# Pre-norm transformer block: layer norm, softmax attention, gated feed-forward

A Trainium2 kernel in Tile, and a series of changes to it. Each change is traced through the code, then its result is given.

The kernel handles two batches of 1024 tokens: layer norm and PE transposes give `xnT`, and matmuls project queries, keys and values, which go to the DRAM tiles `dq` and `dv`. Queries and keys are split into high and low F32R parts, so one 128-row contraction per head adds the four products of 32 dimensions. `scores` fills a ring of `RING` tiles tagged `p`; column maxima pass through `maximum` and the DRAM tile `d2`, after which `less_maximum`, `exponential` and `values` apply the softmax weights, with a ones half in `vones` giving the denominators that `prep_ctx` divides by. The feed-forward part uses weight sums that `weight_sum_steps` stores in `dws`. `Emitter` fixes the emission order by a cost clock, tokens and delayed closures, and tracked dependencies with pool slots supply the waits between engines.

## The inputs

The reference program's inputs, by name, type and shape:

~~~text
L0_attn_x: float32 [2, 1024, 1024]
L0_attn_attn_qkvw: float32 [1024, 3072]
L0_attn_attn_qkvb: float32 [3072]
L0_attn_attn_ow: float32 [1024, 1024]
L0_attn_attn_ob: float32 [1024]
L0_ffn_W_gate: float32 [2752, 1024]
L0_ffn_W_up: float32 [2752, 1024]
L0_ffn_W_down: float32 [1024, 2752]
~~~

## The kernel

This version passes the check below.

~~~python
import math
from contextlib import ExitStack
import concourse.bass as bass
import concourse.tile as tile
from concourse import mybir
from concourse._compat import with_exitstack
from concourse.masks import make_identity
F32 = mybir.dt.float32
F32R = mybir.dt.float32r
AF = mybir.ActivationFunctionType
ALU = mybir.AluOpType
AX = mybir.AxisListType
P = 128
HEADS = 32
HD = 32
NH = 512
EPS = 1e-5
PART = 4
DRAM = bass.MemoryType.DRAM
class Steps:
    def __init__(self):
        self.items = []
    def add(self, fn, cost=0.0, needs=None, gives=None, beat=False):
        self.items.append((fn, cost, needs, gives, beat))
    def slack(self, cost):
        self.add(lambda: None, cost)
    @property
    def cost(self):
        return sum(i[1] for i in self.items)
class Emitter:
    def __init__(self):
        self.done = set()
        self.clock = 0.0
        self.put_off = []
    def later(self, delay, fn, gives=None):
        self.put_off.append((self.clock + delay, len(self.put_off), fn, gives))
    def settle(self, everything=False):
        while True:
            due = [p for p in self.put_off if p is not None and (everything or p[0] <= self.clock)]
            if not due:
                return
            first = min(due, key=lambda p: p[:2])
            self.put_off[self.put_off.index(first)] = None
            first[2]()
            if first[3] is not None:
                self.done.add(first[3])
    def run(self, fill, paced=None, side=()):
        paced = Steps() if paced is None else paced
        left = fill.cost + paced.cost
        beats = sum(i[4] for i in paced.items)
        due = self.clock
        def ready(q):
            return q.items and (q.items[0][2] is None or q.items[0][2] in self.done)
        while fill.items or paced.items:
            q = next((q for q in side if ready(q)), None)
            if q is None:
                go = ready(paced)
                if go and paced.items[0][4] and self.clock < due and ready(fill):
                    go = False
                q = paced if go else fill if ready(fill) else None
            if q is None:
                waiting = [p for p in self.put_off if p is not None]
                assert waiting, ("the steps wait for each other", fill.items[:1], paced.items[:1])
                self.clock = min(p[0] for p in waiting)
                self.settle()
                continue
            fn, cost, needs, gives, beat = q.items.pop(0)
            if beat:
                each = left / beats
                due = max(due, self.clock - each) + each
                beats -= 1
            fn()
            self.clock += cost
            if q is fill or q is paced:
                left -= cost
            if gives is not None:
                self.done.add(gives)
            self.settle()
def merged(main, side):
    out, m, n = Steps(), len(main.items), len(side.items)
    for i, step in enumerate(main.items):
        out.items.append(step)
        out.items.extend(side.items[i * n // m : (i + 1) * n // m])
    return out
class Stream:
    def __init__(self, bufs):
        self.bufs, self.loads, self.at = bufs, [], 0
    def next(self):
        if self.at < len(self.loads):
            self.at += 1
            self.loads[self.at - 1]()
    def begin(self):
        for _ in range(self.bufs):
            self.next()
@with_exitstack
def preln_block_kernel(
    ctx: ExitStack,
    tc: tile.TileContext,
    x: bass.AP,
    w_qk: bass.AP,
    w_v: bass.AP,
    b_qk: bass.AP,
    b_v: bass.AP,
    w_o: bass.AP,
    b_o: bass.AP,
    w_gu: bass.AP,
    w_gu_tail: bass.AP,
    w_dn: bass.AP,
    out: bass.AP,
):
    nc = tc.nc
    B, S, H = x.shape
    G = w_qk.shape[0]
    KC = H // P
    NT = S // P
    NS = S // NH
    NHF = H // NH
    TB = NH // P
    NFULL = w_gu.shape[0]
    F = w_dn.shape[0]
    FT = F - NFULL * P
    assert 2 * FT == P
    HPG = P // HD
    SCALE = 1.0 / math.sqrt(HD)
    MM4, MM1 = 855.0, 230.0
    QTR = 4
    LAG = 2
    RUN = 4
    RING = NT + LAG + RUN + 2
    const = ctx.enter_context(tc.tile_pool(name="const", bufs=1))
    lin = ctx.enter_context(tc.tile_pool(name="lin", bufs=1))
    att = ctx.enter_context(tc.tile_pool(name="att", bufs=1))
    dram = ctx.enter_context(tc.tile_pool(name="dram", bufs=1, space=DRAM))
    psum = ctx.enter_context(tc.tile_pool(name="psum", bufs=1, space=bass.MemoryType.PSUM))
    def ltile(shape, tag, bufs, name, dt=F32):
        return lin.tile(shape, dt, tag=tag, bufs=bufs, name=name)
    def T(name):
        return ltile([P, KC, NH], "T", 2, name)
    def D(name):
        return ltile([P, NH], "D", 10, name)
    def Hs(name):
        return ltile([P, 4, NH], "H", 2, name)
    def M(name):
        return ltile([P, KC // 2, P], "M", 9, name)
    def X(name):
        return ltile([P, H], "X", 5, name)
    def Sm(name, dt=F32):
        return ltile([P, NH], *(("S", 5) if dt == F32 else ("Sr", 3)), name, dt)
    def Pt(name):
        return att.tile([P, S], F32, tag="p", bufs=RING, name=name)
    def lps(name, shape=(P, NH)):
        return psum.tile(list(shape), F32, tag="lin", bufs=3, name=name)
    def small(shape, tag, bufs, name):
        return const.tile(shape, F32, tag=tag, bufs=bufs, name=name)
    ident = const.tile([P, P], F32, tag="ident", name="ident")
    make_identity(nc, ident)
    eps_t = const.tile([P, 1], F32, tag="eps", name="eps_t")
    nc.vector.memset(eps_t, EPS)
    bqk_t = const.tile([P, 2 * G], F32, tag="bqk", name="bqk_t")
    def dtile(shape, name):
        return dram.tile(shape, F32, tag=name, name=name)
    dq = {
        (b, g, w): dtile([P, 2, S], f"dq{b}_{g}_{w}")
        for b in range(B)
        for g in range(G)
        for w in range(2)
    }
    dv = {(b, hf): dtile([S, NH], f"dv{b}_{hf}") for b in range(B) for hf in range(NHF)}
    dctx = {(b, i): dtile([H // QTR, S], f"dctx{b}_{i}") for b in range(B) for i in range(QTR)}
    dsum = {(b, i): dtile([HEADS // QTR, S], f"dsum{b}_{i}") for b in range(B) for i in range(QTR)}
    drec = {(b, i): dtile([HEADS // QTR, S], f"drec{b}_{i}") for b in range(B) for i in range(QTR)}
    dws = [dtile([P, 4, NH], f"dws{c}") for c in range(NFULL)]
    em = Emitter()
    wst = Stream(9)
    dst = Stream(10)
    def layernorm(src, dst_, name, on_act=False):
        st = small([P, NHF, nc.vector.BN_STATS_DIM], "st", 3, f"st_{name}")
        for i in range(NHF):
            nc.vector.bn_stats(st[:, i, :], src[:, i * NH : (i + 1) * NH])
        mv = small([P, nc.vector.BN_AGGR_DIM], "mv", 3, f"mv_{name}")
        nc.vector.bn_aggr(mv, st.rearrange("p a b -> p (a b)"))
        sd = small([P, 1], "sd", 3, f"sd_{name}")
        nc.scalar.activation(sd, mv[:, 1:2], AF.Sqrt, bias=eps_t, scale=1.0)
        rstd = small([P, 1], "rstd", 3, f"rstd_{name}")
        nc.vector.reciprocal(rstd, sd)
        if on_act:
            shift = small([P, 1], "shift", 3, f"shift_{name}")
            nc.vector.tensor_scalar(shift, mv[:, 0:1], rstd, -1.0, ALU.mult, ALU.mult)
            nc.scalar.activation(dst_, src, AF.Identity, bias=shift, scale=rstd)
        else:
            nc.vector.tensor_scalar(dst_, src, mv[:, 0:1], rstd, ALU.subtract, ALU.mult)
    def transpose_steps(q, dstT, src, t, name):
        def go(hf):
            pt = lps(f"pt_{name}_{hf}", (P, 4, P))
            for i in range(4):
                kc = hf * 4 + i
                nc.tensor.transpose(pt[:, i, :], src()[:, kc * P : (kc + 1) * P], ident)
            d = dstT()[:, hf * 4 : hf * 4 + 4, t * P : (t + 1) * P]
            if hf % 2 == 0:
                nc.vector.tensor_copy(d, pt)
            else:
                nc.scalar.copy(d, pt)
        for hf in range(KC // 4):
            q.add(lambda hf=hf: go(hf), 860.0)
    xnT = {}
    def ln1(b):
        tiles = {}
        def load(t):
            tiles[t] = X(f"x_{b}_{t}")
            nc.sync.dma_start(tiles[t], x[b, t * P : (t + 1) * P, :])
        def norm(t):
            layernorm(tiles[t], tiles[t], f"a{b}_{t}", on_act=True)
        def alloc(s):
            xnT[b, s] = T(f"xnT_{b}_{s}")
        def turn(q, u):
            if u % TB == 0:
                q.add(lambda: alloc(u // TB))
            transpose_steps(
                q, lambda: xnT[b, u // TB], lambda: tiles[u], u % TB, f"a{b}_{u}"
            )
        return load, norm, turn
    wqk = {}
    def plan_wqk(b, g):
        def load(w, hk):
            t = M(f"wqk_{b}_{g}_{w}_{hk}")
            nc.sync.dma_start(t, w_qk[g][:, w, hk * KC // 2 : (hk + 1) * KC // 2, :])
            wqk[b, g, w, hk] = t
        for w in range(2):
            for hk in range(2):
                wst.loads.append(lambda w=w, hk=hk: load(w, hk))
    qk_ps = {}
    def qk_steps(q, b, g, halves=None):
        halves = range(NS) if halves is None else halves
        if 0 in halves:
            plan_wqk(b, g)
        def store(w, s, hl, part):
            rows = dq[b, g, w][:, hl, s * NH : (s + 1) * NH]
            nc.sync.dma_start(rows, part.bitcast(F32))
        def project(w, s, kc):
            if kc == 0:
                qk_ps[w, s] = lps(f"pq_{b}_{g}_{w}_{s}")
            ps = qk_ps[w, s]
            hk, k = divmod(kc, KC // 2)
            nc.tensor.matmul(
                ps,
                wqk[b, g, w, hk][:, k, :],
                xnT[b, s][:, kc, :],
                start=(kc == 0),
                stop=(kc == KC - 1),
            )
            if s == NS - 1 and k == KC // 2 - 1:
                wst.next()
            if kc < KC - 1:
                return
            bias = bqk_t[:, w * G + g : w * G + g + 1]
            full = Sm(f"qf_{b}_{g}_{w}_{s}")
            nc.scalar.activation(
                full, ps, AF.Identity, bias=bias, scale=SCALE if w == 0 else 1.0
            )
            hi = Sm(f"hi_{b}_{g}_{w}_{s}", F32R)
            nc.gpsimd.tensor_copy(hi, full)
            lo = Sm(f"lo_{b}_{g}_{w}_{s}", F32R)
            nc.gpsimd.tensor_tensor(lo, full, hi.bitcast(F32), ALU.subtract)
            last = w == 1 and s == NS - 1
            em.later(4000.0, lambda: store(w, s, 0, hi))
            em.later(5500.0, lambda: store(w, s, 1, lo), ("qk", b, g) if last else None)
        for s in halves:
            for w in range(2):
                for kc in range(KC):
                    last = w == 1 and s == NS - 1 and kc == KC - 1
                    q.add(
                        lambda w=w, s=s, kc=kc: project(w, s, kc),
                        MM4,
                        gives=("proj", b, g) if last else None,
                    )
    vst = {}
    def v_steps(q, b, hf, tiles=None):
        tiles = range(NT) if tiles is None else tiles
        st = vst.setdefault((b, hf), {"w": {}})
        cols = slice(hf * NH, (hf + 1) * NH)
        def load_w(kc):
            st["w"][kc] = D(f"wv_{b}_{hf}_{kc}")
            nc.sync.dma_start(st["w"][kc], w_v[:, kc, cols])
        if 0 in tiles:
            for kc in range(KC):
                dst.loads.append(lambda kc=kc: load_w(kc))
        def load_b():
            st["b"] = Sm(f"bv_{b}_{hf}")
            nc.sync.dma_start(st["b"], b_v[cols].partition_broadcast(P))
        def store(t, vv):
            nc.sync.dma_start(dv[b, hf][t * P : (t + 1) * P, :], vv)
        def project(t, kc):
            if kc == 0:
                st["ps"] = lps(f"pvv_{b}_{hf}_{t}")
            nc.tensor.matmul(
                st["ps"],
                xnT[b, t // TB][:, kc, (t % TB) * P : (t % TB + 1) * P],
                st["w"][kc],
                start=(kc == 0),
                stop=(kc == KC - 1),
            )
            if t == NT - 1:
                dst.next()
            if kc < KC - 1:
                return
            vv = Sm(f"vv_{b}_{hf}_{t}")
            nc.vector.tensor_tensor(vv, st["ps"], st["b"], ALU.add)
            last = t == NT - 1
            em.later(3000.0, lambda: store(t, vv), ("v", b, hf) if last else None)
        if 0 in tiles:
            q.add(load_b)
        for t in tiles:
            for kc in range(KC):
                q.add(lambda t=t, kc=kc: project(t, kc), MM4)
    vones = [const.tile([P, NT, 2, HD], F32, tag=f"vones{i}", name=f"vones{i}") for i in range(3)]
    for t in vones:
        nc.gpsimd.memset(t[:, :, 1, :], 1.0)
    part = const.tile([P, P], F32, tag="part", name="part")
    nc.vector.memset(part, 0.0)
    class Head:
        def __init__(self, b, h):
            self.b, self.h, self.g = b, h, h // HPG
            self.hf = self.g // (G // NHF)
            self.name = f"{b}_{h}"
            self.v = vones[(b * HEADS + h) % 3]
            self.p = {}
        def load(self):
            r = (self.h % HPG) * HD
            self.qk = []
            for w, tag in ((0, "qs"), (1, "ks")):
                t = att.tile([P, S], F32R, tag=tag, bufs=2, name=f"{tag}_{self.name}")
                src = dq[self.b, self.g, w][r : r + HD, :, :]
                if w == 0:
                    twice = bass.AP(src.tensor, src.offset, [[S, 2 * HD], [0, 2], [1, S]])
                    nc.sync.dma_start(t.bitcast(F32), twice)
                else:
                    for c in range(2):
                        part = src[:, c, :]
                        twice = bass.AP(part.tensor, part.offset, [part.ap[0], [0, 2], part.ap[1]])
                        nc.sync.dma_start(t[c::2, :].bitcast(F32), twice)
                self.qk.append(t)
        def load_v(self):
            c = (self.h * HD) % NH
            nc.sync.dma_start(
                self.v[:, :, 0, :],
                dv[self.b, self.hf][:, c : c + HD].rearrange("(c p) n -> p c n", p=P),
            )
        def scores(self, kt):
            q, k = self.qk
            ps = psum.tile([P, S], F32, tag="s", bufs=2, name=f"s_{self.name}_{kt}")
            for s in range(NS):
                nc.tensor.matmul(
                    ps[:, s * NH : (s + 1) * NH],
                    k[:, kt * P : (kt + 1) * P],
                    q[:, s * NH : (s + 1) * NH],
                    start=True,
                    stop=True,
                )
            p = self.p[kt] = Pt(f"p_{self.name}_{kt}")
            nc.scalar.copy(p, ps)
            if kt == 1:
                self.top = att.tile([P, S], F32, tag="top", bufs=1, name=f"top_{self.name}")
                nc.vector.tensor_tensor(self.top, ps, self.p[0], ALU.max)
            elif kt > 1:
                nc.vector.tensor_tensor(self.top, ps, self.top, ALU.max)
            if kt == NT - 1:
                self.maximum()
        def maximum(self):
            n = HD // NS
            self.m = att.tile([P, S], F32, tag="m", bufs=2, name=f"m_{self.name}")
            for s in range(NS):
                cols = slice(s * NH, (s + 1) * NH)
                nc.vector.transpose(self.m[:, cols], self.top[:, cols])
                nc.vector.tensor_reduce(
                    part[:, s * n : (s + 1) * n],
                    self.m[:, cols].rearrange("p (b j) -> p b j", j=HD),
                    AX.X,
                    ALU.max,
                )
            d2 = dram.tile([S], F32, tag="d2", bufs=3, name=f"d2_{self.name}")
            neg = small([HD, HD], "neg", 1, f"neg_{self.name}")
            def turn():
                pt = lps(f"top_{self.name}", (P, P))
                nc.tensor.transpose(pt, part, ident)
                nc.vector.tensor_reduce(
                    neg, pt[:HD, :].rearrange("b (a i) -> b i a", i=HD), AX.X, ALU.max, negate=True
                )
            em.later(5000.0, turn)
            em.later(7000.0, lambda: nc.sync.dma_start(d2.rearrange("(b i) -> b i", i=HD), neg))
            em.later(
                9500.0,
                lambda: nc.sync.dma_start(self.m, d2.partition_broadcast(P)),
                ("max", self.b, self.h),
            )
        def less_maximum(self, kt):
            p = self.p[kt]
            eng = nc.vector if kt % 4 == 3 else nc.gpsimd
            eng.tensor_tensor(p, p, self.m, ALU.add)
        def exponential(self, kt):
            nc.scalar.activation(self.p[kt], self.p[kt], AF.Exp)
        def values(self, kt):
            if kt == 0:
                self.acc = psum.tile([P, NH], F32, tag="acc", bufs=1, name=f"acc_{self.name}")
            for s in range(NS):
                nc.tensor.matmul(
                    self.acc[s * 2 * HD : (s + 1) * 2 * HD, :],
                    self.v[:, kt, :, :].rearrange("p a n -> p (a n)"),
                    self.p[kt][:, s * NH : (s + 1) * NH],
                    start=(kt == 0),
                    stop=(kt == NT - 1),
                )
            if kt == NT - 1:
                self.finish()
        def finish(self):
            part, n = divmod(self.h, HEADS // QTR)
            cs = Sm(f"cs_{self.name}")
            nc.scalar.copy(cs, self.acc)
            def store(s):
                r = 2 * s * HD
                cols = slice(s * NH, (s + 1) * NH)
                nc.sync.dma_start(
                    dctx[self.b, part][n * HD : (n + 1) * HD, cols], cs[r : r + HD, :]
                )
                nc.sync.dma_start(dsum[self.b, part][n : n + 1, cols], cs[r + HD : r + HD + 1, :])
            em.later(2500.0, lambda: store(0))
            em.later(2600.0, lambda: store(1), ("ctx", self.b, self.h))
    def attention_steps(cut):
        heads = [Head(b, h) for b in range(B) for h in range(HEADS)]
        lists = [Steps(), Steps()]
        total = len(heads) * NT
        q = lists[0]
        def load_step(k):
            if k < len(heads):
                q.add(heads[k].load, needs=("qk", heads[k].b, heads[k].g))
        load_step(0)
        for n in range(total + NT + LAG + 2):
            if n == cut:
                q = lists[1]
            k, kt = divmod(n, NT)
            if n < total:
                if kt == 0:
                    load_step(k + 1)
                if n == 0:
                    q.add(lambda: em.later(9000.0, lambda: None, ("first",)))
                    q.add(lambda: None, needs=("first",))
                if kt == 2:
                    q.add(heads[k].load_v, needs=("v", heads[k].b, heads[k].hf))
                q.add(lambda k=k, kt=kt: heads[k].scores(kt), 2 * MM1, beat=True)
            else:
                q.add(lambda: None, beat=True)
            k, kt = divmod(n - NT - LAG, NT)
            if 0 <= k < len(heads):
                needs = ("max", heads[k].b, heads[k].h)
                q.add(lambda k=k, kt=kt: heads[k].less_maximum(kt), needs=needs)
            k, kt = divmod(n - NT - LAG - 1, NT)
            if 0 <= k < len(heads):
                q.add(lambda k=k, kt=kt: heads[k].exponential(kt))
            k, kt = divmod(n - NT - LAG - 2, NT)
            if 0 <= k < len(heads) and kt % RUN == RUN - 1:
                for v in range(kt - RUN + 1, kt + 1):
                    q.add(lambda k=k, v=v: heads[k].values(v), MM4)
        return lists
    ctxT = {}
    def prep_ctx(b):
        def recip(i):
            cols = HEADS // QTR * S // P
            sm = small([P, cols], "sums", 2, f"sums_{b}_{i}")
            flat = lambda d: d.rearrange("h s -> (h s)").rearrange("(p c) -> p c", p=P)
            nc.sync.dma_start(sm, flat(dsum[b, i]))
            rc = small([P, cols], "recs", 2, f"recs_{b}_{i}")
            def go():
                nc.vector.reciprocal(rc, sm)
                nc.sync.dma_start(flat(drec[b, i]), rc)
            em.later(4000.0, go, ("rec", b, i))
        def alloc(blk):
            ctxT[b, blk] = T(f"ctx_{b}_{blk}")
        def load(blk, i):
            cols = slice(blk * NH, (blk + 1) * NH)
            n = KC // QTR
            part = ctxT[b, blk][:, i * n : (i + 1) * n, :]
            nc.sync.dma_start(part, dctx[b, i][:, cols].rearrange("(g p) n -> p g n", p=P))
            for g in range(n):
                rec = Sm(f"rec_{b}_{blk}_{i}_{g}")
                for j in range(HPG):
                    nc.sync.dma_start(
                        rec[j * HD : (j + 1) * HD, :],
                        drec[b, i][g * HPG + j, cols].partition_broadcast(HD),
                    )
                nc.gpsimd.tensor_tensor(part[:, g, :], part[:, g, :], rec, ALU.mult)
            em.later(8000.0, lambda: None, ("prep", b, blk, i))
        per = HEADS // QTR
        recips, loads = Steps(), Steps()
        for i in range(QTR):
            recips.add(lambda i=i: recip(i), needs=("ctx", b, (i + 1) * per - 1))
        for blk in range(NS):
            if blk > 0:
                free = ("gu", b, blk - 1)
            else:
                free = ("half", B - 1) if b == 0 else ("gu", b - 1, NS - 1)
            loads.add(lambda blk=blk: alloc(blk), needs=free)
            for i in range(QTR):
                loads.add(lambda blk=blk, i=i: load(blk, i), needs=("rec", b, i))
        return recips, loads
    def oproj_steps(q, b, blk, st):
        st["w"] = {}
        def load_w(hf, g):
            st["w"][hf, g] = D(f"wo_{b}_{blk}_{hf}_{g}")
            nc.sync.dma_start(st["w"][hf, g], w_o[:, g, hf * NH : (hf + 1) * NH])
        for hf in range(NHF):
            for g in range(G):
                dst.loads.append(lambda hf=hf, g=g: load_w(hf, g))
        def load_b(hf):
            st["bo", hf] = Sm(f"bo_{b}_{blk}_{hf}")
            nc.sync.dma_start(st["bo", hf], b_o[hf * NH : (hf + 1) * NH].partition_broadcast(P))
        def load_x(t):
            u = blk * TB + t
            st["x", t] = X(f"x1_{b}_{u}")
            nc.sync.dma_start(st["x", t], x[b, u * P : (u + 1) * P, :])
            for hf in range(NHF):
                xs = st["x", t][:, hf * NH : (hf + 1) * NH]
                nc.gpsimd.tensor_tensor(xs, xs, st["bo", hf], ALU.add)
        def project(hf, t, g):
            if g == 0:
                st["ps"] = lps(f"po_{b}_{blk}_{hf}_{t}")
            nc.tensor.matmul(
                st["ps"],
                ctxT[b, blk][:, g, t * P : (t + 1) * P],
                st["w"][hf, g],
                start=(g == 0),
                stop=(g == G - 1),
            )
            if t == TB - 1:
                dst.next()
            if g == G - 1:
                xs = st["x", t][:, hf * NH : (hf + 1) * NH]
                nc.vector.tensor_tensor(xs, st["ps"], xs, ALU.add)
        def alloc():
            st["xT"] = T(f"xn2T_{b}_{blk}")
        def turn(t):
            transpose_steps(q, lambda: st["xT"], lambda: st["n", t], t, f"f{b}_{blk}_{t}")
        for hf in range(NHF):
            q.add(lambda hf=hf: load_b(hf))
        for t in range(TB):
            q.add(lambda t=t: load_x(t))
        q.slack(6000.0)
        n = KC // QTR
        for hf in range(NHF):
            for t in range(TB):
                for g in range(G):
                    needs = ("prep", b, blk, g // n) if hf == 0 and t == 0 and g % n == 0 else None
                    q.add(lambda hf=hf, t=t, g=g: project(hf, t, g), MM4, needs=needs)
                if hf == NHF - 1:
                    q.add(lambda t=t: norm2(b, blk, t, st))
                    if t == 2:
                        q.add(alloc)
                    if t > 1:
                        turn(t - 2)
        q.add(lambda: None, gives=("oproj", b, blk))
        return turn
    def norm2(b, blk, t, st):
        if t % 2 == 0:
            st["nn", t // 2] = Hs(f"xn2_{b}_{blk}_{t // 2}").rearrange("p (a c) n -> p a (c n)", a=2)
        st["n", t] = st["nn", t // 2][:, t % 2, :]
        layernorm(st["x", t], st["n", t], f"f{b}_{blk}_{t}")
    chunks = list(range(NFULL + 1))
    parts = [chunks[i : i + PART] for i in range(0, len(chunks), PART)]
    def ffn_steps(q, b, blk, st, turn):
        mats = {}
        def load_m(key, src):
            mats[key] = M("m_" + "_".join(str(k) for k in (b, blk) + key))
            nc.sync.dma_start(mats[key], src)
        hk = KC // 2
        quarter = {
            1: lambda c: w_gu[c][:, 0, :hk, :],
            2: lambda c: w_gu[c][:, 0, hk:, :],
            4: lambda c: w_gu[c][:, 1, hk:, :],
        }
        summed = {5: 0, 6: 1, 7: 2, 3: 3}
        def plan_m(c, n):
            if n in quarter:
                src = quarter[n](c)
            else:
                src = dws[c][:, summed[n], :].rearrange("p (k m) -> p k m", k=hk)
            wst.loads.append(lambda: load_m((c, n), src))
        def load_d(c, hf):
            w = st["wd", c, hf] = D(f"wd_{b}_{blk}_{c}_{hf}")
            r0 = min(c * P, F - P)
            nc.sync.dma_start(w, w_dn[r0 : r0 + P, hf * NH : (hf + 1) * NH])
        for pi in range(len(parts)):
            for hf in range(NHF):
                for c in parts[pi]:
                    dst.loads.append(lambda c=c, hf=hf: load_d(c, hf))
        N2 = NH // 2
        sums = {5: 0, 6: 1, 7: 2, 4: 3}
        def combine(i):
            xT = st["xT"]
            if i == 0:
                flat = T(f"sum_{b}_{blk}").rearrange("p a n -> p (a n)")
                st["B"] = flat.rearrange("p (i k n) -> p i k n", i=4, k=hk)
            b11, b12 = xT[:, :hk, :N2], xT[:, :hk, N2:]
            b21, b22 = xT[:, hk:, :N2], xT[:, hk:, N2:]
            t1, t2, t3, t4 = (st["B"][:, j, :, :] for j in range(4))
            in0, in1, out_, eng = (
                (b12, b11, t1, nc.vector),
                (b22, t1, t2, nc.vector),
                (b22, b12, t3, nc.gpsimd),
                (t2, b21, t4, nc.vector),
            )[i]
            eng.tensor_tensor(out_, in0, in1, ALU.subtract)
        def product(c, n, kc):
            if kc == 0:
                st["ps", n] = lps(f"p{n}_{b}_{blk}_{c}", (P, N2))
                if n == 1:
                    st["g", c] = Sm(f"gate_{b}_{blk}_{c}")
                if n == 7:
                    st["u", c] = Sm(f"up_{b}_{blk}_{c}")
            ps = st["ps", n]
            if n in sums:
                rhs = st["B"][:, sums[n], kc, :]
            else:
                half = 0 if n == 1 else hk
                toks = slice(N2, NH) if n == 3 else slice(0, N2)
                rhs = st["xT"][:, half + kc, toks]
            nc.tensor.matmul(
                ps,
                mats[c, n][:, kc, :],
                rhs,
                start=(kc == 0),
                stop=(kc == hk - 1),
            )
            if kc < hk - 1:
                return
            wst.next()
            g0, g1 = st["g", c][:, :N2], st["g", c][:, N2:]
            if n == 1:
                nc.scalar.copy(g1, ps)
            elif n == 2:
                nc.vector.tensor_tensor(g0, ps, g1, ALU.add)
            elif n == 6:
                nc.vector.tensor_tensor(g1, ps, g1, ALU.add)
            else:
                u0, u1 = st["u", c][:, :N2], st["u", c][:, N2:]
                if n == 7:
                    nc.vector.tensor_tensor(u0, ps, g1, ALU.add)
                elif n == 5:
                    nc.vector.tensor_tensor(u1, ps, u0, ALU.add)
                    nc.vector.tensor_tensor(g1, ps, g1, ALU.add)
                elif n == 4:
                    nc.vector.tensor_tensor(u0, u0, ps, ALU.subtract)
                else:
                    nc.vector.tensor_tensor(g1, ps, g1, ALU.add)
                    nc.scalar.activation(st["g", c], st["g", c], AF.Silu)
                    h = st["h", c // PART][:, c % PART, :]
                    nc.vector.tensor_tensor(h, st["g", c], st["u", c], ALU.mult)
        def product_steps(c, order):
            for n in order:
                plan_m(c, n)
                for kc in range(hk):
                    q.add(lambda n=n, kc=kc: product(c, n, kc), MM4 / 2)
        def half_chunk(kc):
            c = NFULL
            if kc == 0:
                st["pt"] = lps(f"pg_{b}_{blk}_{c}")
            ps = st["pt"]
            nc.tensor.matmul(
                ps,
                mats[c, kc // hk][:, kc % hk, :],
                st["xT"][:, kc, :],
                start=(kc == 0),
                stop=(kc == KC - 1),
            )
            if kc % hk == hk - 1:
                wst.next()
            if kc < KC - 1:
                return
            sg = Sm(f"sg_{b}_{blk}_{c}")
            nc.scalar.activation(sg[FT:], ps[:FT], AF.Silu)
            h = st["h", c // PART]
            nc.vector.tensor_tensor(h[FT:, c % PART, :], ps[FT:], sg[FT:], ALU.mult)
        def alloc_h(pi):
            st["h", pi] = Hs(f"h_{b}_{blk}_{pi}")
            if pi == len(parts) - 1:
                nc.gpsimd.memset(st["h", pi][:FT, len(parts[pi]) - 1, :], 0.0)
        def store(t):
            u = blk * TB + t
            nc.sync.dma_start(out[b, u * P : (u + 1) * P, :], st["x", t])
        def down(pi, hf, t, ci):
            part = parts[pi]
            if ci == 0:
                st["pd"] = lps(f"pd_{b}_{blk}_{pi}_{hf}_{t}")
            nc.tensor.matmul(
                st["pd"],
                st["h", pi][:, ci, t * P : (t + 1) * P],
                st["wd", part[ci], hf],
                start=(ci == 0),
                stop=(ci == len(part) - 1),
            )
            if t == TB - 1:
                dst.next()
            if ci == len(part) - 1:
                xs = st["x", t][:, hf * NH : (hf + 1) * NH]
                nc.vector.tensor_tensor(xs, st["pd"], xs, ALU.add)
                if pi == len(parts) - 1 and hf == NHF - 1:
                    em.later(1500.0, lambda: store(t))
        def down_steps(pi):
            for hf in range(NHF):
                for t in range(TB):
                    for ci in range(len(parts[pi])):
                        q.add(lambda hf=hf, t=t, ci=ci: down(pi, hf, t, ci), MM4)
        rest = (6, 7, 5, 4, 3)
        for c in chunks:
            if c % PART == 0:
                q.add(lambda pi=c // PART: alloc_h(pi))
            if c == 0:
                product_steps(0, (1,))
                turn(2)
                product_steps(0, (2,))
                turn(3)
                for i in range(4):
                    q.add(lambda i=i: combine(i))
                product_steps(1, (1, 2))
                product_steps(0, rest)
            elif c == 1:
                product_steps(1, rest)
            elif c < NFULL:
                product_steps(c, (1, 2, 6, 7, 5, 4, 3))
            else:
                for i in range(2):
                    wst.loads.append(
                        lambda i=i: load_m((NFULL, i), w_gu_tail[:, i * hk : (i + 1) * hk, :])
                    )
                for kc in range(KC):
                    q.add(lambda kc=kc: half_chunk(kc), MM4)
                q.add(lambda: None, gives=("gu", b, blk))
            if c % PART == 0 and 0 < c < NFULL - 1:
                down_steps(c // PART - 1)
            if c == NFULL:
                down_steps(len(parts) - 2)
        down_steps(len(parts) - 1)
    def weight_sum_steps():
        q = Steps()
        def start(c):
            hk = KC // 2
            raw = Hs(f"raw{c}").rearrange("p a n -> p (a n)")
            nc.sync.dma_start(raw, w_gu[c].rearrange("p w k m -> p (w k m)"))
            a11, a12, a21, a22 = (raw[:, j * NH : (j + 1) * NH] for j in range(4))
            ws = Hs(f"ws{c}")
            s1, s2, s3, s4 = (ws[:, j, :] for j in range(4))
            def add(out_, in0, in1, op):
                nc.gpsimd.tensor_tensor(out_, in0, in1, op)
            todo = (
                (s1, a21, a22, ALU.add),
                (s2, s1, a11, ALU.subtract),
                (s3, a11, a21, ALU.subtract),
                (s4, a12, s2, ALU.subtract),
            )
            for j, args in enumerate(todo):
                em.later(11000.0 + 6000.0 * j, lambda args=args: add(*args))
            em.later(38000.0, lambda: nc.sync.dma_start(dws[c], ws), ("ws", c))
        for c in range(NFULL):
            q.add(lambda c=c: start(c), needs=("ws", c - 1) if c > 0 else ("v", 0, 0))
        return q
    def joined(qs):
        out_ = Steps()
        for k in qs:
            out_.items.extend(k.items)
        return out_
    with tc.manual_schedule():
        head, fill, keep_qk = Steps(), Steps(), Steps()
        def two(fn, *args, **kw):
            q = Steps()
            fn(q, *args, **kw)
            return q
        def ln_steps(q, b, t0, t1, tools, ahead):
            load, norm, turn = tools
            for t in range(t0, t1):
                if t + ahead < t1:
                    q.add(lambda t=t + ahead: norm(t))
                turn(q, t)
                if t + 5 < NT:
                    q.add(lambda t=t + 5: load(t))
        tools = load, norm, turn = ln1(0)
        for t in range(4):
            head.add(lambda t=t: load(t))
        head.add(lambda: nc.sync.dma_start(bqk_t, b_qk))
        head.add(lambda: nc.gpsimd.tensor_scalar(bqk_t[:, :G], bqk_t[:, :G], SCALE, None, ALU.mult))
        for _ in range(4):
            head.add(wst.next)
        head.add(lambda: load(4))
        for _ in range(8):
            head.add(dst.next)
        for _ in range(5):
            head.add(wst.next)
        head.add(lambda: norm(0))
        ln_steps(head, 0, 0, TB, tools, 1)
        for _ in range(2):
            head.add(dst.next)
        qk_steps(head, 0, 0, [0])
        head.add(lambda: norm(TB))
        side = two(ln_steps, 0, TB, NT, tools, 1)
        head.items += merged(two(v_steps, 0, 0, range(TB)), side).items
        qk_steps(head, 0, 0, [1])
        v_steps(fill, 0, 0, range(TB, NT))
        for g in range(1, G // 2):
            qk_steps(fill, 0, g)
        v_steps(fill, 0, 1)
        for g in range(G // 2, G - 2):
            qk_steps(fill, 0, g)
        tools = load1, norm1, turn1 = ln1(1)
        for t in range(5):
            fill.add(lambda t=t: load1(t))
        qk_steps(fill, 0, G - 2, [0])
        qk_steps(fill, 0, G - 1, [0])
        fill.add(lambda: norm1(0))
        last = two(qk_steps, 0, G - 2, [1])
        qk_steps(last, 0, G - 1, [1])
        fill.items += merged(last, two(ln_steps, 1, 0, TB, tools, 1)).items
        fill.add(lambda: norm1(TB))
        fill.items += merged(
            two(v_steps, 1, 0, range(TB)), two(ln_steps, 1, TB, NT, tools, 1)
        ).items
        v_steps(fill, 1, 0, range(TB, NT))
        for g in range(0, G // 2):
            qk_steps(fill, 1, g)
        v_steps(fill, 1, 1)
        for g in range(G // 2, G - 2):
            qk_steps(fill, 1, g)
        for s in range(NS):
            for g in range(G - 2, G):
                qk_steps(keep_qk, 1, g, [s])
            if s == 0:
                keep_qk.add(lambda: None, gives=("half", 1))
        def tail(q, b):
            for blk in range(NS):
                st = {}
                turn = oproj_steps(q, b, blk, st)
                ffn_steps(q, b, blk, st, turn)
        ffn0, ffn1, keep = Steps(), Steps(), Steps()
        tail(ffn0, 0)
        while keep.cost < 30 * MM4:
            keep.items.insert(0, ffn0.items.pop())
        tail(ffn1, 1)
        first, second = attention_steps(HEADS * NT + 16)
        prep0, prep1 = prep_ctx(0), prep_ctx(1)
        em.run(head)
        em.run(fill, first, side=(*prep0, weight_sum_steps()))
        em.run(joined([keep_qk, ffn0]), second, side=(*prep0, *prep1))
        em.run(keep, side=prep1)
        em.run(ffn1, side=prep1)
        em.settle(True)
def kernel(**inputs):
    import numpy as np
    import concourse.bacc as bacc
    from concourse.bass_utils import run_bass_kernel_spmd
    x = np.ascontiguousarray(inputs["L0_attn_x"])
    qkvw = np.asarray(inputs["L0_attn_attn_qkvw"])
    qkvb = np.asarray(inputs["L0_attn_attn_qkvb"])
    ow = np.asarray(inputs["L0_attn_attn_ow"])
    ob = np.ascontiguousarray(inputs["L0_attn_attn_ob"])
    wg = np.asarray(inputs["L0_ffn_W_gate"])
    wu = np.asarray(inputs["L0_ffn_W_up"])
    wd = np.asarray(inputs["L0_ffn_W_down"])
    H = x.shape[-1]
    F = wg.shape[0]
    G = KC = H // P
    NF = F // P
    gu = np.stack([wg, wu])
    arrays = {
        "in_x": x,
        "in_w_qk": np.ascontiguousarray(
            qkvw[:, : 2 * H].reshape(KC, P, 2, G, P).transpose(3, 1, 2, 0, 4)
        ),
        "in_w_v": np.ascontiguousarray(
            qkvw[:, 2 * H :].reshape(KC, P, H).transpose(1, 0, 2)
        ),
        "in_b_qk": np.ascontiguousarray(qkvb[: 2 * H].reshape(2 * G, P).T),
        "in_b_v": np.ascontiguousarray(qkvb[2 * H :]),
        "in_w_o": np.ascontiguousarray(ow.reshape(KC, P, H).transpose(1, 0, 2)),
        "in_b_o": ob,
        "in_w_gu": np.ascontiguousarray(
            gu[:, : NF * P].reshape(2, NF, P, KC, P).transpose(1, 4, 0, 3, 2)
        ),
        "in_w_gu_tail": np.ascontiguousarray(
            gu[:, NF * P :].reshape(2, F - NF * P, KC, P).transpose(3, 2, 0, 1)
        ).reshape(P, KC, 2 * (F - NF * P)),
        "in_w_dn": np.ascontiguousarray(wd.T),
    }
    nc = bacc.Bacc("TRN2", target_bir_lowering=False, num_devices=1, dynamic_dma_scratch_size=1024)
    args = [
        nc.dram_tensor(name, a.shape, mybir.dt.from_np(a.dtype), kind="ExternalInput").ap()
        for name, a in arrays.items()
    ]
    args.append(nc.dram_tensor("out_0", x.shape, F32, kind="ExternalOutput").ap())
    with tile.TileContext(nc) as tc:
        preln_block_kernel(tc, *args)
    r = run_bass_kernel_spmd(nc, [arrays], core_ids=[0])
    return r.results[0]["out_0"]
~~~

## The check

Each version is built for the chip and then run in the instruction-level simulator with its race detector on. The run must end, and the outputs must be finite and agree with the reference within bounds. A version can fail by a data race (a PSUM bank conflict among them), a semaphore race, a deadlock, NaN or inf, wrong values, a read of memory that it has not written, or a refusal by the build. The simulator fills memory that was never written with NaN and refuses most reads of bytes that still belong to an earlier tile. Tile gives a tile its slot at its first write; tiles of one tag take their slots in the order in which the code first writes them, while other ready work may be reordered; a deadlock over slots is found when the kernel is built.

## Change 1, to the kernel above

~~~diff
--- before.py
+++ after.py
@@ -124,8 +124,8 @@
     SCALE = 1.0 / math.sqrt(HD)
     MM4, MM1 = 855.0, 230.0
     QTR = 4
-    LAG = 2
-    RUN = 4
+    LAG = 3
+    RUN = 2
     RING = NT + LAG + RUN + 2
     const = ctx.enter_context(tc.tile_pool(name="const", bufs=1))
     lin = ctx.enter_context(tc.tile_pool(name="lin", bufs=1))
@@ -160,7 +160,7 @@
     def dtile(shape, name):
         return dram.tile(shape, F32, tag=name, name=name)
     dq = {
-        (b, g, w): dtile([P, 2, S], f"dq{b}_{g}_{w}")
+        (b, g, w): dtile([P, 4, S], f"dq{b}_{g}_{w}")
         for b in range(B)
         for g in range(G)
         for w in range(2)
@@ -315,8 +315,6 @@
     vones = [const.tile([P, NT, 2, HD], F32, tag=f"vones{i}", name=f"vones{i}") for i in range(3)]
     for t in vones:
         nc.gpsimd.memset(t[:, :, 1, :], 1.0)
-    part = const.tile([P, P], F32, tag="part", name="part")
-    nc.vector.memset(part, 0.0)
     class Head:
         def __init__(self, b, h):
             self.b, self.h, self.g = b, h, h // HPG
@@ -329,15 +327,8 @@
             self.qk = []
             for w, tag in ((0, "qs"), (1, "ks")):
                 t = att.tile([P, S], F32R, tag=tag, bufs=2, name=f"{tag}_{self.name}")
-                src = dq[self.b, self.g, w][r : r + HD, :, :]
-                if w == 0:
-                    twice = bass.AP(src.tensor, src.offset, [[S, 2 * HD], [0, 2], [1, S]])
-                    nc.sync.dma_start(t.bitcast(F32), twice)
-                else:
-                    for c in range(2):
-                        part = src[:, c, :]
-                        twice = bass.AP(part.tensor, part.offset, [part.ap[0], [0, 2], part.ap[1]])
-                        nc.sync.dma_start(t[c::2, :].bitcast(F32), twice)
+                src = dq[self.b, self.g, w][r : r + HD, :, :].rearrange("d c n -> (d c) n")
+                nc.sync.dma_start(t.bitcast(F32), src)
                 self.qk.append(t)
         def load_v(self):
             c = (self.h * HD) % NH
@@ -366,32 +357,37 @@
             if kt == NT - 1:
                 self.maximum()
         def maximum(self):
+            part = small([P, HD], "part", 2, f"part_{self.name}")
             n = HD // NS
-            self.m = att.tile([P, S], F32, tag="m", bufs=2, name=f"m_{self.name}")
             for s in range(NS):
-                cols = slice(s * NH, (s + 1) * NH)
-                nc.vector.transpose(self.m[:, cols], self.top[:, cols])
+                turned = att.tile([P, NH], F32, tag="turned", bufs=1, name=f"turned_{self.name}_{s}")
+                nc.vector.transpose(turned, self.top[:, s * NH : (s + 1) * NH])
                 nc.vector.tensor_reduce(
                     part[:, s * n : (s + 1) * n],
-                    self.m[:, cols].rearrange("p (b j) -> p b j", j=HD),
+                    turned.rearrange("p (b j) -> p b j", j=HD),
                     AX.X,
                     ALU.max,
                 )
+            partT = small([P, HD], "partT", 2, f"partT_{self.name}")
+            nc.vector.transpose(partT, part)
+            d1 = dram.tile([P, HD], F32, tag="d1", bufs=3, name=f"d1_{self.name}")
             d2 = dram.tile([S], F32, tag="d2", bufs=3, name=f"d2_{self.name}")
-            neg = small([HD, HD], "neg", 1, f"neg_{self.name}")
-            def turn():
-                pt = lps(f"top_{self.name}", (P, P))
-                nc.tensor.transpose(pt, part, ident)
+            groups = small([HD, P // HD, HD], "groups", 2, f"groups_{self.name}")
+            neg = small([HD, HD], "neg", 2, f"neg_{self.name}")
+            def gather():
+                nc.sync.dma_start(groups, d1.rearrange("(a b) i -> b a i", b=HD))
+            def reduce():
                 nc.vector.tensor_reduce(
-                    neg, pt[:HD, :].rearrange("b (a i) -> b i a", i=HD), AX.X, ALU.max, negate=True
+                    neg, groups.rearrange("b a i -> b i a"), AX.X, ALU.max, negate=True
                 )
-            em.later(5000.0, turn)
-            em.later(7000.0, lambda: nc.sync.dma_start(d2.rearrange("(b i) -> b i", i=HD), neg))
-            em.later(
-                9500.0,
-                lambda: nc.sync.dma_start(self.m, d2.partition_broadcast(P)),
-                ("max", self.b, self.h),
-            )
+            def spread():
+                self.m = att.tile([P, S], F32, tag="m", bufs=2, name=f"m_{self.name}")
+                nc.sync.dma_start(self.m, d2.partition_broadcast(P))
+            em.later(4500.0, lambda: nc.sync.dma_start(d1, partT))
+            em.later(7000.0, gather)
+            em.later(10000.0, reduce)
+            em.later(10500.0, lambda: nc.sync.dma_start(d2.rearrange("(b i) -> b i", i=HD), neg))
+            em.later(13000.0, spread, ("max", self.b, self.h))
         def less_maximum(self, kt):
             p = self.p[kt]
             eng = nc.vector if kt % 4 == 3 else nc.gpsimd
@@ -755,8 +751,8 @@
                 (s4, a12, s2, ALU.subtract),
             )
             for j, args in enumerate(todo):
-                em.later(11000.0 + 6000.0 * j, lambda args=args: add(*args))
-            em.later(38000.0, lambda: nc.sync.dma_start(dws[c], ws), ("ws", c))
+                em.later(8000.0 + 3000.0 * j, lambda args=args: add(*args))
+            em.later(22000.0, lambda: nc.sync.dma_start(dws[c], ws), ("ws", c))
         for c in range(NFULL):
             q.add(lambda c=c: start(c), needs=("ws", c - 1) if c > 0 else ("v", 0, 0))
         return q
~~~

The change sets `LAG` to 3 and `RUN` to 2, widens `dq` to four slices read whole by `load`, routes the maximum through `d1` and `groups`, and shortens the `weight_sum_steps` delays. Two things are to be checked: whether the `p` ring of `RING` slots keeps each score tile until `values` has read it, and whether `store` writes every slice of `dq` that `load` reads.

`scores` writes `p` tile n at step n. At step n `values` serves index n - `NT` - `LAG` - 2 = n - 13 when its `kt` is odd, and reads that tile and the one before it. So an odd tile v is read at step v + 13 and an even one at v + 14. `RING` is 8 + 3 + 2 + 2 = 15, and tile n reuses the slot of tile n - 15, whose `values` step was n - 1 or n - 2. The ring holds.

`dq` is now `[P, 4, S]`. `store` still addresses `dq[b, g, w][:, hl, s * NH : (s + 1) * NH]`, and its two calls pass `hl` 0 with `hi` and `hl` 1 with `lo`. Over both values of `s` they fill slices 0 and 1.

`load` reads `[r : r + HD, :, :]` as `"d c n -> (d c) n"`, which is 32 rows by four slices. Partitions 4d + 2 and 4d + 3 of `qs` come from slices 2 and 3, still NaN from the simulator's fill. The token `("qk", b, g)` only places the load after the stores of slices 0 and 1. The first head's load of `dq` for batch 0, group 0, `w` 0 already reads unwritten memory.

Verdict: it produces NaN or inf.

Result: the version produced NaN or inf.

~~~text
NonfiniteError: dq0_0_0_77 has 65536 nan elements, 50%
~~~

## Change 2, to the kernel above

~~~diff
--- before.py
+++ after.py
@@ -160,7 +160,7 @@
     def dtile(shape, name):
         return dram.tile(shape, F32, tag=name, name=name)
     dq = {
-        (b, g, w): dtile([P, 2, S], f"dq{b}_{g}_{w}")
+        (b, g, w): dtile([HPG, 2, HD, S], f"dq{b}_{g}_{w}")
         for b in range(B)
         for g in range(G)
         for w in range(2)
@@ -234,7 +234,7 @@
         if 0 in halves:
             plan_wqk(b, g)
         def store(w, s, hl, part):
-            rows = dq[b, g, w][:, hl, s * NH : (s + 1) * NH]
+            rows = dq[b, g, w][:, hl, :, s * NH : (s + 1) * NH]
             nc.sync.dma_start(rows, part.bitcast(F32))
         def project(w, s, kc):
             if kc == 0:
@@ -325,19 +325,20 @@
             self.v = vones[(b * HEADS + h) % 3]
             self.p = {}
         def load(self):
-            r = (self.h % HPG) * HD
             self.qk = []
             for w, tag in ((0, "qs"), (1, "ks")):
                 t = att.tile([P, S], F32R, tag=tag, bufs=2, name=f"{tag}_{self.name}")
-                src = dq[self.b, self.g, w][r : r + HD, :, :]
+                src = dq[self.b, self.g, w][self.h % HPG]
+                n = 2 * HD
                 if w == 0:
-                    twice = bass.AP(src.tensor, src.offset, [[S, 2 * HD], [0, 2], [1, S]])
+                    twice = src.rearrange("a d n -> (a d) n")
+                    twice = bass.AP(twice.tensor, twice.offset, [[0, 2], *twice.ap])
                     nc.sync.dma_start(t.bitcast(F32), twice)
                 else:
                     for c in range(2):
-                        part = src[:, c, :]
-                        twice = bass.AP(part.tensor, part.offset, [part.ap[0], [0, 2], part.ap[1]])
-                        nc.sync.dma_start(t[c::2, :].bitcast(F32), twice)
+                        part = src[c]
+                        twice = bass.AP(part.tensor, part.offset, [[0, 2], *part.ap])
+                        nc.sync.dma_start(t[c * n : (c + 1) * n, :].bitcast(F32), twice)
                 self.qk.append(t)
         def load_v(self):
             c = (self.h * HD) % NH
~~~

The change lays `dq` out as `[HPG, 2, HD, S]` and makes `load` fill `qs` and `ks` in blocks of `HD` partitions instead of interleaved rows. Two things are to be checked: whether `store` puts the partitions of `part` into `dq` in head-and-dimension order, and whether the rows of `qs` and `ks` meet as all four high and low products of the same dimension.

`part` in `store` is `hi` or `lo`, whose partition 32i + d holds dimension d of the group's head i. The destination `dq[b, g, w][:, hl, :, s * NH : (s + 1) * NH]` walks i over 4, d over 32, then 512 columns. Both sides have 128 rows of 512 in the same order, so partition 32i + d lands in `dq[i, hl, d]`. Two calls with `hl` 0 and 1 and two values of `s` cover the whole tile, and the token `("qk", b, g)` comes with the last of them, so `load` is emitted after every store.

`load` takes `self.h % HPG` as i. For `w == 0` the 64 rows `(a d)` are read twice through `[0, 2]`, so partition 64j + 32a + d of `qs` holds part a of dimension d. For `w == 1`, `src[c]` is read twice into partitions 64c to 64c + 63, so partition 64c + 32j + d of `ks` holds part c of dimension d.

On partition 64u + 32v + d the matmul multiplies key part u by query part v of one dimension d. The pairs (u, v) take all four values once each, so the sum over 128 partitions is the full score.

Verdict: it passes the check.

Result: the version passed the check.

## Change 3, to the kernel above

~~~diff
--- before.py
+++ after.py
@@ -755,8 +755,8 @@
                 (s4, a12, s2, ALU.subtract),
             )
             for j, args in enumerate(todo):
-                em.later(11000.0 + 6000.0 * j, lambda args=args: add(*args))
-            em.later(38000.0, lambda: nc.sync.dma_start(dws[c], ws), ("ws", c))
+                em.later(8000.0 + 3000.0 * j, lambda args=args: add(*args))
+            em.later(22000.0, lambda: nc.sync.dma_start(dws[c], ws), ("ws", c))
         for c in range(NFULL):
             q.add(lambda c=c: start(c), needs=("ws", c - 1) if c > 0 else ("v", 0, 0))
         return q
~~~

The change shortens the delays in `weight_sum_steps` before the four additions and before the store to `dws[c]`. Two things are to be checked: whether each addition is still emitted after the instructions that write its inputs and before the store of `ws`, and whether the two slots of tag `H` can pass from one chunk's `raw` and `ws` to the next without a circular wait.

`start` emits the load of `raw` at once and queues the rest with `em.later`. The four additions fall due at 8000, 11000, 14000 and 17000 after the start, the store at 22000. `settle` always takes the smallest due time first, so even a clock jump past several keeps `s1`, `s2`, `s3`, `s4`, store. `s2` reads `s1`, `s4` reads `s2`, and the store reads all of `ws`; every reader is emitted behind its writer. The delays are spacing only: if the load is still in flight at the first addition, the tracked dependency on `raw` holds it.

`start(c)` needs `("ws", c - 1)`, given when the store of the previous `ws` has been emitted. In this run tag `H` therefore sees first writes in the order raw, ws, next raw, next ws; its other users, `norm2` and `alloc_h`, come in later runs. The next `raw` takes the slot whose last reader is `s4`; the next `ws` takes the slot whose last reader is the store to `dws[c]`. Both readers are already emitted and wait on their own chunk's load and additions and on earlier instructions of their queues, so each slot wait points backwards and no circle closes.

A chunk's chain drops from 38000 to 22000 clock units, so every chunk is stored sooner for `load_m`, and each chunk after the first starts sooner.

Verdict: it passes the check.

Result: the version passed the check.
